# A change to a kernel

A Trainium2 kernel in Tile for eight cores. Each change is traced through the code before it is run; then its result is given, and at the end why.

## The reference

~~~python
import numpy as np
import jax
import jax.numpy as jnp
def _softmax(x, axis=-1):
    return jax.nn.softmax(x, axis=axis)
def _gelu(x):
    return jax.nn.gelu(x, approximate=True)
def _silu(x):
    return jax.nn.silu(x)
def _sigmoid(x):
    return jax.nn.sigmoid(x)
def _layernorm(x, axis=-1, eps=1e-05):
    m = jnp.mean(x, axis=axis, keepdims=True)
    v = jnp.var(x, axis=axis, keepdims=True)
    return (x - m) / jnp.sqrt(v + eps)
def _scatter_add(tgt, idx, src, axis=0):
    return tgt.at[idx].add(src)
def _segment_sum(src, seg, n):
    return jax.ops.segment_sum(src, seg, n)
kernel_name = 'mk_cond_resid_d1_seqx_r2_e96b3f'
def setup_float32(seed: int=0):
    np.random.seed(seed)
    _w = jnp.asarray
    def _rec_inputs():
        import jax
        import jax.numpy as jnp
        _rk = jax.random.key(0)
        x = -0.0003929 + 0.9999 * jax.random.normal(jax.random.fold_in(_rk, 1), (128, 128, 512), jnp.float32)
        _lenS = 128 - jax.random.randint(jax.random.fold_in(_rk, 7), (128,), 0, max(1, 128 // 4) + 1, jnp.int32)
        _lenS2 = 128 - jax.random.randint(jax.random.fold_in(_rk, 8), (128,), 0, max(1, 128 // 4) + 1, jnp.int32)
        cond_2048 = 0.00782532 + 1.00527 * jax.random.normal(jax.random.fold_in(_rk, 11), (128, 1024), jnp.float32)
        return (x, cond_2048)
    x, cond_2048 = _rec_inputs()
    def _L0_cond_setup():
        import jax, jax.numpy as jnp
        import numpy as np
        B, S, D_MODEL, D_INNER, D_STATE = (4, 2048, 512, 1024, 16)
        key = jax.random.key(0)
        ks = jax.random.split(key, 12)
        inp = {'x': jax.random.normal(ks[0], (B, S, D_MODEL), jnp.float32), 't_emb': jax.random.normal(ks[1], (B, D_INNER), jnp.float32), 'W_in': jax.random.normal(ks[2], (2 * D_INNER, D_MODEL), jnp.float32) * 0.02, 'W_conv': jax.random.normal(ks[3], (D_INNER, 1, 4), jnp.float32) * 0.1, 'b_conv': jnp.zeros((D_INNER,), jnp.float32), 'ln_g': jnp.ones((D_INNER,), jnp.float32), 'ln_b': jnp.zeros((D_INNER,), jnp.float32), 'W_xproj': jax.random.normal(ks[4], (3 * D_STATE, D_INNER), jnp.float32) * 0.02, 'W_dt': jax.random.normal(ks[5], (D_STATE, D_STATE), jnp.float32) * 0.01, 'b_dt': jax.random.uniform(ks[6], (D_STATE,), jnp.float32) * 0.1, 'A_log': jax.random.normal(ks[7], (D_STATE,), jnp.float32) * 0.1, 'D': jnp.ones((D_INNER,), jnp.float32) * 0.1, 'W_out': jax.random.normal(ks[8], (D_MODEL, D_INNER), jnp.float32) * 0.02}
        return inp
    _L0_cond_all = _L0_cond_setup()
    _L0_cond_in = {k: v for k, v in _L0_cond_all.items() if k in ('W_in', 'W_conv', 'b_conv', 'ln_g', 'ln_b', 'W_xproj', 'W_dt', 'b_dt', 'A_log', 'D', 'W_out')}
    del _L0_cond_all
    return {'x': x, 'cond_2048': cond_2048, 'L0_cond_W_in': _L0_cond_in['W_in'], 'L0_cond_W_conv': _L0_cond_in['W_conv'], 'L0_cond_b_conv': _L0_cond_in['b_conv'], 'L0_cond_ln_g': _L0_cond_in['ln_g'], 'L0_cond_ln_b': _L0_cond_in['ln_b'], 'L0_cond_W_xproj': _L0_cond_in['W_xproj'], 'L0_cond_W_dt': _L0_cond_in['W_dt'], 'L0_cond_b_dt': _L0_cond_in['b_dt'], 'L0_cond_A_log': _L0_cond_in['A_log'], 'L0_cond_D': _L0_cond_in['D'], 'L0_cond_W_out': _L0_cond_in['W_out']}
def reference_float32(x, cond_2048, L0_cond_W_in, L0_cond_W_conv, L0_cond_b_conv, L0_cond_ln_g, L0_cond_ln_b, L0_cond_W_xproj, L0_cond_W_dt, L0_cond_b_dt, L0_cond_A_log, L0_cond_D, L0_cond_W_out):
    import jax
    import jax.numpy as jnp
    def _L0_cond_ref(x, t_emb, W_in, W_conv, b_conv, ln_g, ln_b, W_xproj, W_dt, b_dt, A_log, D, W_out):
        import jax, jax.numpy as jnp
        import numpy as np
        B, S, D_MODEL, D_INNER, D_STATE = (4, 2048, 512, 1024, 16)
        d_inner = W_conv.shape[0]
        d_state = A_log.shape[0]
        xr, gate = jnp.split(x @ W_in.T, 2, axis=-1)
        xr = xr + t_emb[:, None, :]
        xc = jax.lax.conv_general_dilated(xr.transpose(0, 2, 1), W_conv, (1,), [(3, 0)], feature_group_count=d_inner, dimension_numbers=('NCH', 'OIH', 'NCH')) + b_conv[None, :, None]
        xc = jax.nn.silu(xc).transpose(0, 2, 1)
        mu = xc.mean(-1, keepdims=True)
        var = xc.var(-1, keepdims=True)
        xn = (xc - mu) / jnp.sqrt(var + 1e-05) * ln_g + ln_b
        Bm, Cm, dt = jnp.split(xn @ W_xproj.T, 3, axis=-1)
        dt = jnp.tanh(dt @ W_dt.T + b_dt) * 0.01
        A = -jnp.tanh(A_log)
        Ad = 1.0 + dt * A
        Bd = Bm * jnp.minimum(jnp.linalg.norm(xn, axis=-1, keepdims=True), 1.0)
        h0 = jnp.zeros((xn.shape[0], d_state, d_inner), xn.dtype)
        def step(h, inputs):
            ad, bd, xt, ct = inputs
            h = jnp.clip(h * ad[:, :, None] + bd[:, :, None] * xt[:, None, :], -10.0, 10.0)
            yt = jnp.einsum('bd,bdh->bh', ct, h)
            return (h, yt)
        _, ys = jax.lax.scan(step, h0, (Ad.transpose(1, 0, 2), Bd.transpose(1, 0, 2), xn.transpose(1, 0, 2), Cm.transpose(1, 0, 2)))
        y = ys.transpose(1, 0, 2) + D * xn
        return y * jax.nn.silu(gate) @ W_out.T
    x = x + _L0_cond_ref(x, cond_2048, L0_cond_W_in, L0_cond_W_conv, L0_cond_b_conv, L0_cond_ln_g, L0_cond_ln_b, L0_cond_W_xproj, L0_cond_W_dt, L0_cond_b_dt, L0_cond_A_log, L0_cond_D, L0_cond_W_out)
    return x
_drawn_inputs = setup_float32
def setup_float32(seed=0):
    import zlib
    import numpy as np
    out = dict(_drawn_inputs(seed))
    spreads = {'L0_cond_b_conv': (0.0, 0.1),
     'L0_cond_ln_g': (1.0, 0.2),
     'L0_cond_ln_b': (0.0, 0.1),
     'L0_cond_D': (0.10000000149011612, 0.6)}
    factors = {'L0_cond_W_dt': 34.564, 'L0_cond_b_dt': 27.367, 'L0_cond_A_log': 8.0}
    for name, (base, spread) in spreads.items():
        noise = np.random.default_rng([zlib.crc32(name.encode()), seed]).standard_normal(out[name].shape)
        drawn = base * np.exp(spread * noise) if base else spread * noise
        out[name] = jnp.asarray(drawn.astype(out[name].dtype))
    for name, factor in factors.items():
        out[name] = (out[name] * factor).astype(out[name].dtype)
    return out
def setup_inputs():
    return {k: jnp.asarray(v).astype(jnp.bfloat16) for k, v in setup_float32(0).items()}
def reference(**inputs):
    out = reference_float32(**{k: v.astype(jnp.float32) for k, v in inputs.items()})
    return jax.tree.map(lambda v: v.astype(jnp.bfloat16), out)
~~~

## The kernel

This version passes the check below. Lines that stand in the diff are not repeated here, as marked.

~~~python
from contextlib import ExitStack
import ml_dtypes
import numpy as np
import concourse.bass as bass
from concourse import mybir
from concourse.dve_ops import TENSOR_ADD_SAT
F32 = mybir.dt.float32
F16 = mybir.dt.float16
BF16 = mybir.dt.bfloat16
ACT = mybir.ActivationFunctionType
ALU = mybir.AluOpType
NB = 16
S = 128
DM = 512
DI = 1024
TB = 16
NK = S // TB
PREFIX = "L0_cond_"
def input_shard_spec():
    eight = ("core_a", "core_b", "hbm")
    return {"x": (eight, None, None), "cond_2048": (eight, None)}
def _constants():
    p = np.arange(128)
    j, tq, b = p // 32, (p // 8) % 4, p % 8
    t = tq * 4 + j
    dp = np.zeros((128, 4, 128), np.float16)
    for s in range(4):
        dp[(p + 32 * s) % 128, s, p] = 1
    pi = np.zeros((128, 128), np.float32)
    pi[p, t * 8 + b] = 1
    hot = np.zeros((128, 2, 16, 8), np.float32)
# ... lines 32 to 54 stand in the diff
    with ctx:
        _body(ctx, tc, nc, ins, outs)
def _body(ctx, tc, nc, ins, outs):
    x, cond = ins["x"], ins["cond_2048"]
    W = {k[len(PREFIX):]: v for k, v in ins.items() if k.startswith(PREFIX)}
# ... lines 60 to 108 stand in the diff
    wcr = cst.tile([8, 512], BF16, name="wcr")
    nc.scalar.dma_start(out=wcr[:], in_=W["W_conv"][:, :, :].rearrange("(o p) a q -> o (p a q)", p=128))
    pv = bank(BF16)
    nc.tensor.transpose(pv[:, 0:24], vrow[:], idb[0:24, 0:24])
    wcv = wcr[:].rearrange("o (p q) -> o q p", q=4)
    for q in range(4):
        nc.tensor.transpose(pv[:, 24 + 8 * q:32 + 8 * q], wcv[:, q, :], idb[0:8, 0:8])
    cvec = cst.tile([128, 56], F32, name="cvec")
    nc.vector.tensor_copy(out=cvec[:], in_=pv[:, 0:56])
    lng, lnb, bcv = cvec[:, 0:8], cvec[:, 8:16], cvec[:, 16:24]
    diagw = cst.tile([128, 8, 4, 128], F16, name="diagw")
    dg = cst.tile([128, 8, 128], F16, name="dg")
    for c in range(8):
        for q in range(4):
            nc.vector.tensor_scalar(out=diagw[:, c, q, :], in0=dp[:, 0, :], scalar1=cvec[:, 24 + q * 8 + c:25 + q * 8 + c], scalar2=None, op0=ALU.mult)
# ... lines 124 to 148 stand in the diff
    srp = bank()
    for c in range(8):
        nc.tensor.matmul(srp[:, 0:48], lhsT=ones[:], rhs=wp[:, c, 0:48], start=(c == 0), stop=(c == 7))
    for c in range(8):
        nc.tensor.matmul(srp[:, 64:112], lhsT=bB[:, c, :], rhs=wraw[:, c, :], start=(c == 0), stop=(c == 7))
    srow = cst.tile([128, 2, 48], F32, name="srow")
    nc.vector.tensor_copy(out=srow[:], in_=srp[:, 0:128].rearrange("p (a m) -> p a m", a=2)[:, :, 0:48])
    small = cst.tile([16, 2], BF16, name="small")
# ... lines 157 to 163 stand in the diff
    nc.vector.tensor_scalar(out=bda[:, 1:2], in0=bda[:, 1:2], scalar1=-0.01, scalar2=None, op0=ALU.mult)
    xr = cst.tile([128, 8, 2, 19, 8], F16, name="xr")
    half = cst.tile([128, 2], F32, name="half")
    nc.vector.memset(half[:], 0.5)
    zero16 = cst.tile([128, 16], F32, name="zero16")
    nc.vector.memset(zero16[:], 0.0)
    NW = 2
    WYs, MSs = [], []
    for i in range(NW):
        wy = cst.tile([128, 2, 16, 32], F16, name=f"wy{i}")
        nc.gpsimd.memset(wy[:], 0.0)
        WYs.append(wy)
        ms = cst.tile([128, 2, 128], F16, name=f"ms{i}")
        nc.gpsimd.memset(ms[:], 0.0)
# ... lines 178 to 194 stand in the diff
            nc.gpsimd.memset(xr[:, :, :, 0:3, :].rearrange("p c g t b -> p (c g) (t b)"), 0.0)
# ... lines 196 to 208 stand in the diff
            nc.scalar.copy(out=xr[:, cp * 2:cp * 2 + 2, :, 3:19, :].rearrange("p c g t b -> p (c g) (t b)"),
                           in_=ps[:].rearrange("p (e n) -> p e n", n=128))
            yield
        for cp in range(4):
            ps = bank()
            for a in range(2):
                c = cp * 2 + a
                for g in range(2):
                    for q in range(4):
                        nc.tensor.matmul(ps[:, a * 256 + g * 128:a * 256 + (g + 1) * 128], lhsT=diagw[:, c, q, :],
                                         rhs=xr[:, c, g, q:q + 16, :].rearrange("p (u j) b -> p j u b", j=4), start=(q == 0), stop=(q == 3))
            for a in range(2):
                c = cp * 2 + a
                nc.scalar.activation(xc[:, c, :, 96:224], ps[:, a * 256:(a + 1) * 256].rearrange("p (g n) -> p g n", g=2), ACT.Silu, bias=bcv[:, c:c + 1])
            for a in range(2):
# ... lines 224 to 229 stand in the diff
            for g in range(2):
                for c in range(8):
                    nat = xc[:, c, g, 96:224]
                    nc.tensor.matmul(psv[:, g, 0:128], lhsT=nat, rhs=nat, start=(c == 0 and g == 0), stop=(c == 7), skip_group_check=True)
                    nc.tensor.matmul(psv[:, g, 128:177], lhsT=nat, rhs=wp[:, c, :], start=False, stop=(c == 7), skip_group_check=True)
            pr = wrk.tile([128, 2, 49], F32, name="pr", tag="pr")
            nc.scalar.copy(out=pr[:], in_=psv[:, :, 128:177])
            e2 = wrk.tile([128, 2], F32, name="e2", tag="e2")
# ... lines 238 to 244 stand in the diff
            nc.vector.tensor_scalar(out=sv[:, 0, :], in0=pr[:, :, 48], scalar1=-1.0 / DI, scalar2=None, op0=ALU.mult)
            nc.vector.tensor_tensor(out=sv[:, 3, :], in0=sv[:, 0, :], in1=sv[:, 0, :], op=ALU.mult)
            nc.vector.scalar_tensor_tensor(out=sv[:, 3, :], in0=e2[:], scalar=1.0 / DI, in1=sv[:, 3, :], op0=ALU.mult, op1=ALU.subtract)
# ... lines 248 to 254 stand in the diff
            for gh in range(4):
                nc.tensor.matmul(pm[:, gh * 128:(gh + 1) * 128], lhsT=ms[:, gh // 2, :], rhs=dp[:, (4 - gh) % 4, :], start=True, stop=True)
            msT = wrk.tile([128, 512], F16, name="msT", tag="msT", bufs=1)
# ... lines 258 to 273 stand in the diff
                    nc.tensor.matmul(ps[:, c4 * 128:(c4 + 1) * 128], lhsT=xc[:, c, g, (3 - gh) * 32:(3 - gh) * 32 + 128], rhs=dg[:, c, :], start=(c4 == 0), stop=False, skip_group_check=True)
                nc.tensor.matmul(ps[:], lhsT=msT[:, gh * 128:(gh + 1) * 128], rhs=gb[:, h * 512:(h + 1) * 512], start=False, stop=True, skip_group_check=True)
# ... lines 276 to 282 stand in the diff
            for gh in range(4):
                nc.tensor.matmul(pn[:, gh // 2:gh // 2 + 1], lhsT=dp[:, gh, :], rhs=n2b[:, gh:gh + 1], start=(gh % 2 == 0), stop=(gh % 2 == 1))
            sB = wrk.tile([128, 2], F32, name="sB", tag="sB")
            nc.vector.tensor_copy(out=sB[:], in_=pn[:, 0:2])
            nc.gpsimd.tensor_tensor(out=sB[:], in0=sB[:], in1=half[:], op=ALU.pow)
            nc.vector.scalar_tensor_tensor(out=sB[:], in0=sB[:], scalar=1.0, in1=sv[:, 2, :], op0=ALU.min, op1=ALU.mult)
            t3 = wrk.tile([128, 2, 48], F32, name="t3", tag="t3")
            L = wrk.tile([128, 2, 3, 128], F16, name="L", tag="L")
            for g in range(2):
                nc.vector.scalar_tensor_tensor(out=t3[:, g, :], in0=srow[:, 0, :], scalar=sv[:, 0, g:g + 1], in1=pr[:, g, 0:48], op0=ALU.mult, op1=ALU.add)
                nc.vector.scalar_tensor_tensor(out=t3[:, g, :], in0=srow[:, 1, :], scalar=sv[:, 1, g:g + 1], in1=t3[:, g, :], op0=ALU.mult, op1=ALU.add)
                nc.vector.tensor_scalar(out=t3[:, g, 0:16], in0=t3[:, g, 0:16], scalar1=sB[:, g:g + 1], scalar2=None, op0=ALU.mult)
# ... lines 295 to 308 stand in the diff
            P = st["P"] = wrk.tile([128, 2, 16], F32, name="P", tag="P")
            for g in range(2):
                init = 1.0 if k == 0 else ST[k - 1]["P"][:, g, 15:16]
                nc.vector.tensor_tensor_scan(out=P[:, g, :], data0=av[:, g, :], data1=zero16[:], initial=init, op0=ALU.mult, op1=ALU.add)
            rP = wrk.tile([128, 2, 16], F32, name="rP", tag="rP")
            nc.vector.reciprocal(out=rP[:], in_=P[:])
            hl = st["hl"] = wrk.tile([128, 2, 2, 16], F32, name="hl", tag="hl")
            nc.gpsimd.tensor_scalar(out=hl[:, 0], in0=rP[:], scalar1=10.0, scalar2=1.0, op0=ALU.mult, op1=ALU.mult)
            nc.gpsimd.tensor_scalar(out=hl[:, 1], in0=rP[:], scalar1=-10.0, scalar2=1.0, op0=ALU.mult, op1=ALU.mult)
            BT = wrk.tile([128, 2, 16], F32, name="BT", tag="BT")
            nc.vector.tensor_tensor(out=BT[:], in0=scv[:, :, 0, :], in1=rP[:], op=ALU.mult)
# ... lines 320 to 325 stand in the diff
            for g in range(2):
# ... lines 327 to 337 stand in the diff
            wc = wrk.tile([128, 4, 128], F16, name="wc", tag="wc", bufs=1)
            nc.scalar.copy(out=wc[:].rearrange("p a b -> p (a b)"), in_=pw[:])
# ... lines 340 to 348 stand in the diff
        for gh in range(4):
# ... lines 350 to 355 stand in the diff
            hn = hp.tile([128, DI], F16, name="h", tag="h")
# ... lines 357 to 362 stand in the diff
        st = ST[k]
        st["yb"] = []
        for g in range(2):
            for h in range(2):
                gh = g * 2 + h
                ps = bank()
                nc.tensor.matmul(ps[:], lhsT=dp[:, gh, :], rhs=st["xd"][g][:, h, :], start=True, stop=False, skip_group_check=True)
                for u in range(4):
                    for j in range(4):
                        t = u * 4 + j
                        nc.tensor.matmul(ps[32 * j:32 * j + 32, :], lhsT=st["WY"][:, g, t, :], rhs=st["h"][t][g][:, h * 512:(h + 1) * 512], start=False, stop=(u == 3), skip_group_check=True)
                yb = wrk.tile([128, 512], BF16, name="yb", tag="yb", bufs=5)
# ... lines 375 to 383 stand in the diff
                ps = bank()
# ... lines 385 to 405 stand in the diff
        with tc.collective(replica_groups=[list(range(8))], shared_outs=[ev[:, :, :]], sems=1) as cc:
# ... lines 407 to 438 stand in the diff
~~~

## The check

Each version is built for the chip and then run in the instruction-level simulator with its race detector on. The run must end, and the outputs must be finite and agree with the reference within bounds. A version can fail by a data race, a semaphore race, a deadlock, NaN or inf, wrong values, a read of memory that it has not written, or a refusal by the build. The simulator fills memory that was never written with NaN and refuses most reads of bytes that still belong to an earlier tile. Tile gives a tile its slot at its first write; tiles of one tag take their slots in the order in which the code first writes them, while other ready work may be reordered; a deadlock over slots is found when the kernel is built.

## Change 1, to the kernel above

~~~diff
--- before.py
+++ after.py
@@ -32,23 +32,26 @@
     for g in range(2):
         for bb in range(8):
             hot[g * 8 + bb, g, :, bb] = 1
-    bf = lambda a: a.astype(ml_dtypes.bfloat16)
-    m48 = np.zeros((48, 48), np.float32)
+    m48 = np.zeros((128, 48), np.float32)
     m48[:32, :32] = np.eye(32)
-    rep = np.zeros((16, 128), np.float32)
-    rep[p % 16, p] = 1
-    return {
-        "dp": dp,
-        "pi": bf(pi),
-        "idb": bf(np.eye(128, dtype=np.float32)),
-        "hot": bf(hot.reshape(128, 256)),
-        "mtok": (b[:, None] == np.arange(8)).astype(np.float16),
-        "rt": (t[:, None] == np.arange(16)).astype(np.float16),
-        "mbd": ((p // 16)[:, None] == np.arange(8)).astype(np.float16),
-        "mt4": (tq[:, None] == np.arange(4)).astype(np.float16),
-        "m48": bf(m48),
-        "rep": bf(rep),
-    }
+    rep = np.zeros((128, 128), np.float32)
+    rep[p[:16], :] = (np.arange(128)[None, :] % 16 == np.arange(16)[:, None])
+    half = [
+        ("dp", dp.reshape(128, 512)),
+        ("mtok", b[:, None] == np.arange(8)),
+        ("rt", t[:, None] == np.arange(16)),
+        ("mbd", (p // 16)[:, None] == np.arange(8)),
+        ("mt4", tq[:, None] == np.arange(4)),
+    ]
+    brain = [
+        ("idb", np.eye(128)),
+        ("piT", pi.T),
+        ("pi", pi),
+        ("hot", hot.reshape(128, 256)),
+        ("m48", m48),
+        ("rep", rep),
+    ]
+    return half, brain
 def kernel(tc, ins, outs):
     nc = tc.nc
     ctx = ExitStack()
@@ -60,49 +63,68 @@
     out = outs[0]
     cst = ctx.enter_context(tc.sbuf_pool(name="cst", bufs=1))
     wrk = ctx.enter_context(tc.sbuf_pool(name="wrk", bufs=2))
-    hp = ctx.enter_context(tc.sbuf_pool(name="hp", bufs=37))
+    hp = ctx.enter_context(tc.sbuf_pool(name="hp", bufs=36))
     pu = ctx.enter_context(tc.psum_pool(name="pu", bufs=3))
     pb = ctx.enter_context(tc.psum_pool(name="pb", bufs=2))
     def bank(dtype=F32):
         return pb.tile([128, 512 if dtype == F32 else 1024], dtype, name="bank", tag="bank")
     C = {}
-    for n, a in _constants().items():
-        src = nc.inline_tensor(a, name="c_" + n)
-        dt = BF16 if a.dtype == ml_dtypes.bfloat16 else F16
-        C[n] = cst.tile(list(a.shape), dt, name="k_" + n)
-        nc.scalar.dma_start(out=C[n][:], in_=src[:])
-    dp, idb = C["dp"], C["idb"]
+    for parts, dt, npdt, nm in zip(_constants(), (F16, BF16), (np.float16, ml_dtypes.bfloat16), ("ch", "cb")):
+        arr = np.concatenate([np.asarray(v, np.float32) for _, v in parts], axis=1).astype(npdt)
+        t_ = cst.tile(list(arr.shape), dt, name="k_" + nm)
+        (nc.scalar if nm == "cb" else nc.gpsimd).dma_start(out=t_[:], in_=nc.inline_tensor(arr, name="c_" + nm)[:])
+        o = 0
+        for n, v in parts:
+            C[n] = t_[:, o:o + v.shape[1]]
+            o += v.shape[1]
+    dp = C["dp"].rearrange("p (s n) -> p s n", s=4)
+    idb = C["idb"]
     xs = []
-    xv = x[:, :, :].rearrange("(g b) (k q j) d -> k g j q b d", g=2, k=NK, j=4)
+    xdr = [nc.dram_tensor(f"xrel{k}", [2, 128, DM], BF16) for k in range(NK)]
+    def relay_x(k, engs=(nc.sync, nc.sync)):
+        if k < NK:
+            for g in range(2):
+                engs[g].dma_start(out=xdr[k][g].rearrange("(t b) d -> b t d", b=8), in_=x[g * 8:g * 8 + 8, k * TB:(k + 1) * TB, :])
     def load_x(k):
-        t_ = wrk.tile([128, 2, DM], BF16, name="x", tag="x", bufs=3)
-        for g in range(2):
-            for j in range(4):
-                for q in range(4):
-                    nc.sync.dma_start(out=t_[32 * j + 8 * q:32 * j + 8 * q + 8, g, :], in_=xv[k, g, j, q])
+        t_ = wrk.tile([128, 2, DM], BF16, name="x", tag="x", bufs=4)
+        nc.sync.dma_start(out=t_[:], in_=xdr[k][:, :, :].rearrange("g p d -> p g d"))
         xs.append(t_)
+    relay_x(0, (nc.sync, nc.scalar))
     load_x(0)
-    wtmp = ctx.enter_context(tc.sbuf_pool(name="wtmp", bufs=2))
+    relay_x(1)
     winT = cst.tile([128, 4, 2 * DI], BF16, name="winT")
     woutT = cst.tile([128, 8, DM], BF16, name="woutT")
-    def load_win(half):
-        for r2 in range(4):
-            wt = wtmp.tile([128, 2, DM], BF16, name="wt", tag="wt")
-            r = half * 8 + r2 * 2
-            nc.sync.dma_start(out=wt[:], in_=W["W_in"][r * 128:(r + 2) * 128, :].rearrange("(a p) d -> p a d", p=128))
-            pt = bank(BF16)
-            for a in range(2):
-                for kd in range(4):
-                    nc.tensor.transpose(pt[:, (kd * 2 + a) * 128:(kd * 2 + a + 1) * 128], wt[:, a, kd * 128:(kd + 1) * 128], idb[:])
-            nc.scalar.copy(out=winT[:, :, r * 128:(r + 2) * 128], in_=pt[:].rearrange("p (k c) -> p k c", k=4))
-    def load_wout():
+    WT = []
+    def fetch_win(r):
+        wt = hp.tile([128, 2, DM], BF16, name="wt", tag="h")
+        nc.sync.dma_start(out=wt[:], in_=W["W_in"][r * 128:(r + 2) * 128, :].rearrange("(a p) d -> p a d", p=128))
+        WT.append((r, wt))
+    for r in range(0, 8, 2):
+        fetch_win(r)
+    def turn_win():
+        r, wt = WT.pop(0)
+        pt = bank(BF16)
+        for a in range(2):
+            for kd in range(4):
+                nc.tensor.transpose(pt[:, (kd * 2 + a) * 128:(kd * 2 + a + 1) * 128], wt[:, a, kd * 128:(kd + 1) * 128], idb)
+        nc.scalar.copy(out=winT[:, :, r * 128:(r + 2) * 128], in_=pt[:].rearrange("p (k c) -> p k c", k=4))
+    def late_weights():
+        for r in range(8, 16, 2):
+            fetch_win(r)
+        wts = []
         for r in range(4):
-            wt = wtmp.tile([128, DI], BF16, name="wt", tag="wt")
+            wt = hp.tile([128, DI], BF16, name="wt", tag="h")
             nc.sync.dma_start(out=wt[:], in_=W["W_out"][r * 128:(r + 1) * 128, :])
+            wts.append(wt)
+        for _ in range(4):
+            turn_win()
+            yield
+        for r in range(4):
             pt = bank(BF16)
             for c in range(8):
-                nc.tensor.transpose(pt[:, c * 128:(c + 1) * 128], wt[:, c * 128:(c + 1) * 128], idb[:])
+                nc.tensor.transpose(pt[:, c * 128:(c + 1) * 128], wts[r][:, c * 128:(c + 1) * 128], idb)
             nc.scalar.copy(out=woutT[:, :, r * 128:(r + 1) * 128], in_=pt[:].rearrange("p (c m) -> p c m", c=8))
+            yield
     vrow = cst.tile([24, 128], BF16, name="vrow")
     for i, n in enumerate(("ln_g", "ln_b", "b_conv")):
         nc.scalar.dma_start(out=vrow[8 * i:8 * i + 8, :], in_=W[n][:].rearrange("(o p) -> o p", p=128))
@@ -124,25 +146,24 @@
         nc.vector.tensor_scalar(out=dg[:, c, :], in0=dp[:, 0, :], scalar1=lng[:, c:c + 1], scalar2=None, op0=ALU.mult)
     te = cst.tile([128, DI], BF16, name="te")
     nc.gpsimd.memset(te[:], 0.0)
-    nc.scalar.dma_start(out=te[0:16, :], in_=cond[:, :])
-    gb = cst.tile([128, DI], BF16, name="gb")
-    nc.gpsimd.memset(gb[:], 0.0)
-    nc.scalar.dma_start(out=gb[0:1, :], in_=W["ln_g"][:].unsqueeze(0))
-    nc.scalar.dma_start(out=gb[1:2, :], in_=W["ln_b"][:].unsqueeze(0))
+    nc.gpsimd.dma_start(out=te[0:16, :], in_=cond[:, :])
+    nc.gpsimd.dma_start(out=te[16:17, :], in_=W["ln_g"][:].unsqueeze(0))
+    nc.gpsimd.dma_start(out=te[17:18, :], in_=W["ln_b"][:].unsqueeze(0))
+    gb = te
     dbc = cst.tile([128, DI], BF16, name="dbc")
-    nc.scalar.dma_start(out=dbc[:], in_=W["D"][:].partition_broadcast(128))
-    wx = wtmp.tile([48, DI], BF16, name="wx", tag="wt")
+    nc.gpsimd.dma_start(out=dbc[:], in_=W["D"][:].partition_broadcast(128))
+    wx = hp.tile([48, DI], BF16, name="wx", tag="h")
     nc.scalar.dma_start(out=wx[:], in_=W["W_xproj"][:, :])
     nc.scalar.dma_start(out=C["m48"][32:48, 32:48], in_=W["W_dt"][:, :].rearrange("a b -> b a"), allow_slow_non_contiguous=True)
     wps = bank()
     for c in range(8):
-        nc.tensor.matmul(wps[:, c * 48:(c + 1) * 48], lhsT=wx[:, c * 128:(c + 1) * 128], rhs=C["m48"][:], start=True, stop=True)
+        nc.tensor.matmul(wps[:, c * 48:(c + 1) * 48], lhsT=wx[:, c * 128:(c + 1) * 128], rhs=C["m48"][0:48, :], start=True, stop=True)
     wraw = cst.tile([128, 8, 48], F16, name="wraw")
     nc.vector.tensor_copy(out=wraw[:], in_=wps[:, 0:384].rearrange("p (c m) -> p c m", c=8))
     wp = cst.tile([128, 8, 49], F16, name="wp")
     nc.vector.memset(wp[:], 1.0)
     nc.vector.tensor_tensor(out=wp[:, :, 0:48], in0=wraw[:], in1=lng.unsqueeze(2).to_broadcast([128, 8, 48]), op=ALU.mult)
-    bB = wtmp.tile([128, 8, 128], F16, name="bB", tag="wt")
+    bB = hp.tile([128, 8, 128], F16, name="bB", tag="h")
     nc.vector.tensor_copy(out=bB[:], in_=lnb.unsqueeze(2).to_broadcast([128, 8, 128]))
     ones = cst.tile([128, 128], F16, name="ones")
     nc.vector.memset(ones[:], 1.0)
@@ -157,7 +178,7 @@
     nc.scalar.dma_start(out=small[:, 0:1], in_=W["b_dt"][:].unsqueeze(1), allow_slow_non_contiguous=True)
     nc.scalar.dma_start(out=small[:, 1:2], in_=W["A_log"][:].unsqueeze(1), allow_slow_non_contiguous=True)
     bap = bank()
-    nc.tensor.matmul(bap[:, 0:2], lhsT=C["rep"][:], rhs=small[:], start=True, stop=True)
+    nc.tensor.matmul(bap[:, 0:2], lhsT=C["rep"][0:16, :], rhs=small[:], start=True, stop=True)
     bda = cst.tile([128, 2], F32, name="bda")
     nc.vector.tensor_copy(out=bda[:, 0:1], in_=bap[:, 0:1])
     nc.scalar.activation(bda[:, 1:2], bap[:, 1:2], ACT.Tanh)
@@ -178,17 +199,19 @@
         MSs.append(ms)
     hzero = hp.tile([128, DI], F16, name="h", tag="h")
     nc.gpsimd.memset(hzero[:], 0.0)
-    load_win(0)
+    for _ in range(4):
+        turn_win()
     ST = {}
-    def phase1(k):
+    def front(k):
         st = ST[k] = {}
         if k + 1 < NK:
             load_x(k + 1)
+        relay_x(k + 2)
         pt = bank(BF16)
         for kd in range(4):
             for g in range(2):
-                nc.tensor.transpose(pt[:, (kd * 2 + g) * 128:(kd * 2 + g + 1) * 128], xs[k][:, g, kd * 128:(kd + 1) * 128], idb[:])
-        xT = st["xT"] = wrk.tile([128, 4, 2, 128], BF16, name="xT", tag="xT", bufs=3)
+                nc.tensor.transpose(pt[:, (kd * 2 + g) * 128:(kd * 2 + g + 1) * 128], xs[k][:, g, kd * 128:(kd + 1) * 128], C["piT"])
+        xT = st["xT"] = wrk.tile([128, 4, 2, 128], BF16, name="xT", tag="xT", bufs=4)
         nc.scalar.copy(out=xT[:].rearrange("p a b c -> p (a b c)"), in_=pt[:])
         yield
         if k == 0:
@@ -196,13 +219,13 @@
         else:
             nc.gpsimd.tensor_copy(out=xr[:, :, :, 0:3, :].rearrange("p c g t b -> p (c g) (t b)"),
                                   in_=xr[:, :, :, 16:19, :].rearrange("p c g t b -> p (c g) (t b)"))
-        xc = st["xc"] = wrk.tile([128, 8, 2, 224], F16, name="xc", tag="xc", bufs=1)
+        xc = st["xc"] = wrk.tile([128, 8, 2, 224], F16, name="xc", tag="xc", bufs=2)
         for cp in range(4):
             ps = bank()
             for a in range(2):
                 c = cp * 2 + a
                 o = ps[:, a * 256:(a + 1) * 256]
-                nc.tensor.matmul(o, lhsT=te[:, c * 128:(c + 1) * 128], rhs=C["hot"][:], start=True, stop=False, skip_group_check=True)
+                nc.tensor.matmul(o, lhsT=te[:, c * 128:(c + 1) * 128], rhs=C["hot"], start=True, stop=False, skip_group_check=True)
                 for kd in range(4):
                     for g in range(2):
                         nc.tensor.matmul(o[:, g * 128:(g + 1) * 128], lhsT=winT[:, kd, c * 128:(c + 1) * 128], rhs=xT[:, kd, g, :].rearrange("p (j u b) -> p u j b", u=4, j=4), start=False, stop=(kd == 3), skip_group_check=True)
@@ -224,6 +247,9 @@
                 c = cp * 2 + a
                 nc.gpsimd.tensor_copy(out=xc[:, c, :, 0:96], in_=xc[:, c, :, 128:224])
             yield
+    def back(k):
+        st = ST[k]
+        xc = st["xc"]
         with tc.high_priority():
             ps = bank()
             psv = ps[:].rearrange("p (g n) -> p g n", g=2)
@@ -238,7 +264,6 @@
             for g in range(2):
                 junk = wrk.tile([128, 128], F32, name="junk", tag="junk", bufs=1)
                 nc.vector.tensor_tensor_reduce(out=junk[:], in0=psv[:, g, 0:128], in1=dp[:, 0, :], scale=1.0, scalar=0.0, op0=ALU.mult, op1=ALU.add, accum_out=e2[:, g:g + 1])
-        yield
         with tc.high_priority():
             sv = wrk.tile([128, 4, 2], F32, name="sv", tag="sv")
             ms = MSs[k % NW]
@@ -248,7 +273,7 @@
             nc.vector.tensor_scalar(out=sv[:, 3, :], in0=sv[:, 3, :], scalar1=0.0, scalar2=1e-5, op0=ALU.max, op1=ALU.add)
             nc.gpsimd.tensor_tensor(out=sv[:, 1, :], in0=sv[:, 3, :], in1=half[:], op=ALU.pow)
             nc.vector.reciprocal(out=sv[:, 2, :], in_=sv[:, 1, :])
-            nc.vector.tensor_copy(out=ms[:, :, 0:3], in_=sv[:, 0:3, :].rearrange("p a g -> p g a"))
+            nc.vector.tensor_copy(out=ms[:, :, 16:19], in_=sv[:, 0:3, :].rearrange("p a g -> p g a"))
         yield
         with tc.high_priority():
             pm = bank()
@@ -258,16 +283,16 @@
             nc.scalar.copy(out=msT[:], in_=pm[:])
             pr2 = bank()
             for gh in range(4):
-                nc.tensor.matmul(pr2[:, gh:gh + 1], lhsT=dp[:, (4 - gh) % 4, :], rhs=ms[:, gh // 2, 2:3], start=True, stop=True)
+                nc.tensor.matmul(pr2[:, gh:gh + 1], lhsT=dp[:, (4 - gh) % 4, :], rhs=ms[:, gh // 2, 18:19], start=True, stop=True)
             rs = wrk.tile([128, 4], F32, name="rs", tag="rs")
             nc.scalar.copy(out=rs[:], in_=pr2[:, 0:4])
         yield
-        with tc.high_priority():
-            xn = st["xn"] = [wrk.tile([128, 2, 512], F16, name=f"xn{g}", tag=f"xn{g}", bufs=2) for g in range(2)]
-            xd = st["xd"] = [wrk.tile([128, 2, 512], F16, name=f"xd{g}", tag=f"xd{g}", bufs=2) for g in range(2)]
-            n2 = wrk.tile([128, 4], F32, name="n2", tag="n2")
-            for gh in range(4):
-                g, h = gh // 2, gh % 2
+        yield
+        xn = st["xn"] = [wrk.tile([128, 2, 512], F16, name=f"xn{g}", tag=f"xn{g}", bufs=2) for g in range(2)]
+        n2 = wrk.tile([128, 4], F32, name="n2", tag="n2")
+        for gh in range(4):
+            g, h = gh // 2, gh % 2
+            with tc.high_priority():
                 ps = bank()
                 for c4 in range(4):
                     c = h * 4 + c4
@@ -276,7 +301,10 @@
                 nc.scalar.activation(xn[g][:, h, :], ps[:], ACT.Copy, scale=rs[:, gh:gh + 1])
                 jk = wrk.tile([128, 512], BF16, name="jk", tag="jk", bufs=1)
                 nc.scalar.activation(jk[:], xn[g][:, h, :], ACT.Square, accum_out=n2[:, gh:gh + 1])
-                nc.gpsimd.tensor_tensor(out=xd[g][:, h, :], in0=xn[g][:, h, :], in1=dbc[:, h * 512:(h + 1) * 512], op=ALU.mult)
+            if gh % 2:
+                yield
+        yield
+        with tc.high_priority():
             n2b = wrk.tile([128, 4], BF16, name="n2b", tag="n2b")
             nc.scalar.copy(out=n2b[:], in_=n2[:])
             pn = bank()
@@ -295,14 +323,15 @@
                 nc.vector.tensor_scalar(out=t3[:, g, 16:48], in0=t3[:, g, 16:48], scalar1=sv[:, 2, g:g + 1], scalar2=None, op0=ALU.mult)
                 nc.gpsimd.tensor_tensor(out=L[:, g, :, :].rearrange("p s (b d) -> p s b d", b=8),
                                         in0=t3[:, g, :].rearrange("p (s d) -> p s d", s=3).unsqueeze(2).to_broadcast([128, 3, 8, 16]),
-                                        in1=C["mtok"][:].unsqueeze(1).unsqueeze(3).to_broadcast([128, 3, 8, 16]), op=ALU.mult)
+                                        in1=C["mtok"].unsqueeze(1).unsqueeze(3).to_broadcast([128, 3, 8, 16]), op=ALU.mult)
+        yield
         yield
         with tc.high_priority():
             sc = bank()
             scv = sc[:, 0:96].rearrange("p (g s t) -> p g s t", g=2, s=3)
             for g in range(2):
                 for s_ in range(3):
-                    nc.tensor.matmul(scv[:, g, s_, :], lhsT=L[:, g, s_, :], rhs=C["rt"][:], start=True, stop=True)
+                    nc.tensor.matmul(scv[:, g, s_, :], lhsT=L[:, g, s_, :], rhs=C["rt"], start=True, stop=True)
             av = wrk.tile([128, 2, 16], F32, name="av", tag="av")
             nc.scalar.activation(av[:], scv[:, :, 2, :], ACT.Tanh, bias=bda[:, 0:1])
             nc.vector.tensor_scalar(out=av[:], in0=av[:], scalar1=bda[:, 1:2], scalar2=1.0, op0=ALU.mult, op1=ALU.add)
@@ -320,6 +349,7 @@
             CP = wrk.tile([128, 2, 16], F32, name="CP", tag="CP")
             nc.vector.tensor_tensor(out=CP[:], in0=scv[:, :, 1, :], in1=P[:], op=ALU.mult)
         yield
+        yield
         with tc.high_priority():
             Lt = wrk.tile([128, 2, 224], F16, name="Lt", tag="Lt")
             WY = st["WY"] = WYs[k % NW]
@@ -327,11 +357,11 @@
                 for lo, n, j0 in ((96, 4, 0), (0, 3, 1)):
                     nc.gpsimd.tensor_tensor(out=Lt[:, g, lo:lo + 32 * n].rearrange("p (j u b) -> p j u b", j=n, u=4),
                                             in0=BT[:, g, :].rearrange("p (u j) -> p j u", j=4)[:, j0:j0 + n, :].unsqueeze(3).to_broadcast([128, n, 4, 8]),
-                                            in1=C["mbd"][:].unsqueeze(1).unsqueeze(1).to_broadcast([128, n, 4, 8]), op=ALU.mult)
+                                            in1=C["mbd"].unsqueeze(1).unsqueeze(1).to_broadcast([128, n, 4, 8]), op=ALU.mult)
                 for u in range(4):
                     nc.gpsimd.tensor_tensor(out=WY[:, g, u * 4:u * 4 + 4, u * 8:u * 8 + 8],
                                             in0=CP[:, g, u * 4:u * 4 + 4].unsqueeze(2).to_broadcast([128, 4, 8]),
-                                            in1=C["mbd"][:].unsqueeze(1).to_broadcast([128, 4, 8]), op=ALU.mult)
+                                            in1=C["mbd"].unsqueeze(1).to_broadcast([128, 4, 8]), op=ALU.mult)
             pw = bank()
             for gh in range(4):
                 nc.tensor.matmul(pw[:, gh * 128:(gh + 1) * 128], lhsT=Lt[:, gh // 2, (3 - gh) * 32:(3 - gh) * 32 + 128], rhs=dp[:, 0, :], start=True, stop=True)
@@ -340,9 +370,9 @@
             WU = st["WU"] = wrk.tile([128, 4, 4, 128], F16, name="WU", tag="WU")
             for gh in range(4):
                 nc.gpsimd.tensor_tensor(out=WU[:, gh], in0=wc[:, gh, :].unsqueeze(1).to_broadcast([128, 4, 128]),
-                                        in1=C["mt4"][:].unsqueeze(2).to_broadcast([128, 4, 128]), op=ALU.mult)
-        yield
-    def scan_step(k, t):
+                                        in1=C["mt4"].unsqueeze(2).to_broadcast([128, 4, 128]), op=ALU.mult)
+        yield
+    def burst(k, t):
         st = ST[k]
         j, u = t % 4, t // 4
         us = [pu.tile([128, DI], F32, name="u", tag="u") for _ in range(2)]
@@ -350,6 +380,9 @@
             g, h = gh // 2, gh % 2
             r = 32 * ((j + gh) % 4)
             nc.tensor.matmul(us[g][:, h * 512:(h + 1) * 512], lhsT=st["WU"][r:r + 32, gh, u, :], rhs=st["xn"][g][r:r + 32, h, :], start=True, stop=True)
+        return us
+    def scan_step(k, t, us):
+        st = ST[k]
         hs = []
         for g in range(2):
             prev = hzero if (k == 0 and t == 0) else (st["h"][t - 1][g] if t else ST[k - 1]["h"][15][g])
@@ -357,6 +390,14 @@
             nc.vector.custom_op(TENSOR_ADD_SAT, out=hn[:], in0=prev[:], in1=us[g][:], s0=st["hl"][:, 0, g, t:t + 1], s1=st["hl"][:, 1, g, t:t + 1])
             hs.append(hn)
         st.setdefault("h", []).append(hs)
+    def make_xd(k):
+        st = ST[k]
+        st["xd"] = []
+        for g in range(2):
+            xd = wrk.tile([128, 2, 512], F16, name=f"xd{g}", tag=f"xd{g}", bufs=1)
+            for h in range(2):
+                nc.gpsimd.tensor_tensor(out=xd[:, h, :], in0=st["xn"][g][:, h, :], in1=dbc[:, h * 512:(h + 1) * 512], op=ALU.mult)
+            st["xd"].append(xd)
     evs = [nc.dram_tensor(f"ev{i}", [8, 128, 2 * DM], BF16) for i in range(NK)]
     ov = out[:, :, :].rearrange("(r g b) (k q j) d -> k g j q b r d", r=8, g=2, k=NK, j=4)
     def phase_y(k):
@@ -375,9 +416,9 @@
                 nc.scalar.copy(out=yb[:], in_=ps[:])
                 st["yb"].append(yb)
                 yield
+    ov = out[:, :, :].rearrange("(r g b) (k t) d -> k r g t b d", r=8, g=2, k=NK)
     def phase3(k):
         st = ST[k]
-        ot = wrk.tile([128, 2, DM], BF16, name="ot", tag="ot")
         for g in range(2):
             sg = wrk.tile([128, 2, 512], BF16, name="sg", tag="sg")
             for h in range(2):
@@ -385,21 +426,24 @@
                 for kd in range(4):
                     nc.tensor.matmul(ps[:], lhsT=st["xT"][:, kd, g, :], rhs=winT[:, kd, DI + h * 512:DI + (h + 1) * 512], start=(kd == 0), stop=(kd == 3))
                 nc.scalar.activation(sg[:, h, :], ps[:], ACT.Silu)
-                yield
-            for h in range(2):
                 yb = st["yb"][g * 2 + h]
                 nc.gpsimd.tensor_tensor(out=yb[:], in0=yb[:], in1=sg[:, h, :], op=ALU.mult)
                 yield
+        zTs = []
+        for g in range(2):
             pt = bank(BF16)
             for c in range(8):
-                nc.tensor.transpose(pt[:, c * 128:(c + 1) * 128], st["yb"][g * 2 + c // 4][:, (c % 4) * 128:(c % 4 + 1) * 128], idb[:])
+                nc.tensor.transpose(pt[:, c * 128:(c + 1) * 128], st["yb"][g * 2 + c // 4][:, (c % 4) * 128:(c % 4 + 1) * 128], C["pi"])
             zT = wrk.tile([128, 8, 128], BF16, name="zT", tag="zT")
             nc.scalar.copy(out=zT[:].rearrange("p a b -> p (a b)"), in_=pt[:])
-            yield
+            zTs.append(zT)
+            yield
+        ot = wrk.tile([128, 2, DM], BF16, name="ot", tag="ot")
+        for g in range(2):
             ps = bank()
-            nc.tensor.matmul(ps[:], lhsT=idb[:], rhs=xs[k][:, g, :], start=True, stop=False)
+            nc.tensor.matmul(ps[:], lhsT=idb, rhs=xs[k][:, g, :], start=True, stop=False)
             for c in range(8):
-                nc.tensor.matmul(ps[:], lhsT=zT[:, c, :], rhs=woutT[:, c, :], start=False, stop=(c == 7))
+                nc.tensor.matmul(ps[:], lhsT=zTs[g][:, c, :], rhs=woutT[:, c, :], start=False, stop=(c == 7))
             nc.scalar.copy(out=ot[:, g, :], in_=ps[:])
             yield
         ev = evs[k]
@@ -407,32 +451,39 @@
             (recv,) = cc.sems
             cc.remote_dma_broadcast_einops(ev[:, :, :], ot[:].rearrange("p g d -> p (g d)"), remote_sem=recv, repeat="R p f -> S R p f", strict_dest=False)
             cc.wait_inc(recv, 16, acquire=[ev[:, :, :]])
-        for g in range(2):
-            for j in range(4):
-                for q in range(4):
-                    p0 = 32 * j + 8 * q
-                    nc.sync.dma_start(out=ov[k, g, j, q], in_=ev[:, p0:p0 + 8, g * DM:(g + 1) * DM].rearrange("r b d -> b r d"))
-        yield
-    def drain(gen):
-        for _ in gen:
-            pass
-    drain(phase1(0))
-    load_win(1)
-    load_wout()
-    for k in range(NK):
-        for t in range(TB):
-            scan_step(k, t)
-        if k:
-            drain(phase_y(k - 1))
-        gens = []
-        if k + 1 < NK:
-            gens.append(phase1(k + 1))
-        gens.append(phase3(k - 1)) if k else None
+        for r in range(8):
+            for g in range(2):
+                nc.sync.dma_start(out=ov[k, r, g], in_=ev[r, :, g * DM:(g + 1) * DM].rearrange("(t b) d -> t b d", b=8))
+    def drain(*gens):
+        gens = list(gens)
         while gens:
             for g_ in list(gens):
-                try:
-                    next(g_)
-                except StopIteration:
+                if next(g_, 1) == 1:
                     gens.remove(g_)
-    drain(phase_y(NK - 1))
-    drain(phase3(NK - 1))
+    def chain(*gens):
+        for g_ in gens:
+            yield from g_
+    with tc.manual_schedule(engines={mybir.EngineType.PE}):
+        drain(front(0))
+        drain(back(0), front(1))
+        us = burst(0, 0)
+        for k in range(NK):
+            side = back(k + 1) if k + 1 < NK else iter(())
+            main = chain(late_weights() if k == 0 else chain(phase_y(k - 1), phase3(k - 1)), front(k + 2) if k + 2 < NK else iter(()))
+            n_main = (8 if k == 0 else 12) + (9 if k + 2 < NK else 0)
+            done = 0
+            for t in range(TB):
+                scan_step(k, t, us)
+                if t + 1 < TB:
+                    us = burst(k, t + 1)
+                next(side, None)
+                while done < (t + 1) * n_main / TB:
+                    next(main, None)
+                    done += 1
+                if t == 8:
+                    make_xd(k)
+            drain(side, main)
+            if k + 1 < NK:
+                us = burst(k + 1, 0)
+        drain(phase_y(NK - 1))
+        drain(phase3(NK - 1))
~~~

### Trace

1. The diff, in order.
- `_constants` returns two lists, packed into tiles `k_ch` (F16, 512+8+16+8+4 = 548 columns) and `k_cb` (BF16, 128+128+128+256+48+128 = 816 columns). `m48` and `rep` grow to 128 rows.
- `hp` goes from 37 to 36 slots and `wtmp` is gone. `wt`, `wx` and `bB` move to tag `h`.
- x is staged through DRAM tensors `xrel{k}`; `x` and `xT` get 4 slots.
- `gb` becomes `te`, with ln_g and ln_b in rows 16 and 17; `ms` columns move from 0:3 to 16:19.
- `phase1` splits into `front` (`xc` bufs=2) and `back`; `scan_step` splits into `burst` and `scan_step`. `xd` moves to `make_xd` (bufs=1).
- Transposes use `piT` and `pi`; the output DMAs use natural token order.
- A new loop runs under `manual_schedule` for PE.

2. Constants. Slices follow list order, so offsets match. Each constant is sliced from a [128, n] tile: `C["m48"][0:48, :]` meets `wx` with K=48, and `C["rep"][0:16, :]` meets `small` with K=16. `rep[i, n]` is 1 when n%16 == i, as before. The W_dt DMA into `C["m48"][32:48, 32:48]` follows the `k_cb` load in code on the same tile, so Tile orders it. The other constants occupy other columns.

3. Does sharing `te` add a wrong term? `hot` is nonzero only in rows g*8+bb, which are 0..15, so ln_g and ln_b in rows 16 and 17 meet zeros. For the other use, `pm` has `lhsT=ms`, so msT row m is `ms` column m: rows 16, 17, 18 carry sv0, sv1, sv2 and all others are zero from the memset. Rows 0..15 of cond meet zeros, row 16 gives sv0*ln_g, row 17 gives sv1*ln_b, and row 18 meets zeroed `te`. `pr2` reads `18:19`, which is sv2. The sums equal the old ones, and every `te` row is written by memset or DMA.

4. x staging. `relay_x` writes row t*8+b of `xdr[k][g]` from x[g*8+b, k*16+t], with shapes [8,16,512] on both sides. Reads come from `load_x(k)`: x0 and x1 are relayed before `front(0)` loads x1, and `front(k)` relays k+2 for `front(k+1)` to load. Is the DRAM write ordered before the read? Queue position alone would not do it: the Trainium skill's DMA page says two DMAs on one queue are not ordered and the first's semaphore must be waited for. Tile supplies that wait if it tracks these tensors. `ev`, also from `nc.dram_tensor`, is handed to `acquire=[ev[:, :, :]]` and then read by `nc.sync` DMAs that have no wait of their own, so tracking of such a tensor is what the code relies on there. This is strong evidence but not a printed proof for `xdr`; some risk remains.

5. Token order. `pi[p, t*8+b] = 1`. The TensorE page of the Trainium skill gives a transpose as in.T @ identity, so with `piT` column p of the result is natural row t*8+b of x, which restores the old p order in `xT`. In `phase3`, `pi` sends row p of `yb` to column t*8+b, so `zT` is natural. The residual `xs[k]` with `idb` is natural as well. `ev` rows then split as `(t b)`, and `ov[k, r, g]` is t b d. All agree. A permutation moves one value per output, so no precision is lost.

6. Generator counts. `front` yields 1+4+4 = 9; `late_weights` 8; `phase_y` 4; `phase3` 4+2+2 = 8. So n_main is 17 at k=0, 21 at k=1..5 and 12 at k=6,7. The collective after `phase3`'s last yield runs on the next `next(main)` or in `drain`. `back` yields 11 times: sv at 1, msT at 2, empty 3, xn at 4 and 5, empty 6, L at 7, empty 8, P at 9, empty 10, WU/WY at 11. All fit in 16 steps.

7. Is `WYs[(k+1) % 2]` overwritten before `phase_y(k-1)` reads it? The write is in the 11th `next(side)`, at t=10. `phase_y(k-1)` finishes at t=2 for 21 items, and for 12 items at t=4 ((4+1)*12/16 = 3.75, so the fourth item). Reads precede the write in code, hence Tile keeps them ahead.

8. Slots of `h`. On entering chunk k>0, 32 tiles of chunk k-1 are live and 4 slots are free, which covers t=0 and 1. At k=1, after t=0 main runs gh=0 and gh=1, so all 16 g=0 tiles are released before burst 3. At k=6, gh=0 comes after t=0, gh=1 after t=1, gh=2 after t=2, gh=3 after t=4. Step 2 needs two slots: 16 come free after gh=1, enough for steps 2..9, and gh=3 is queued after burst 5. Tile draws slots from a free pool, so a g=1 tile may take a released g=0 slot; in-order PE does not close a cycle. Chunk 0: the 8 late `wt` tiles beside at most 16 h tiles by t=7 stay under 36, and all are turned by then.

9. PSUM. `pu` takes 3*2 banks and `pb` 2, making 8. `burst(k, t+1)` needs two `u` tiles: one is free, the second waits for `scan_step(k, t)` g=0, which depends only on work earlier in code and released slots. Each `bank` is filled and consumed in code before its generator's next yield, so interleaving puts no foreign PE instruction in code between a bank's first write and its last read. In `back`, `pm` is read by the `msT` copy independently of `pr2`. No cycle.

10. Other slots. `front(k+2)` loads x(k+3) after `phase3(k-1)` in code, leaving x(k)..x(k+3), four. `xT` needs k..k+2. `xc(k+2)` reuses xc(k)'s slot after `back(k)`. `xn(k+1)` needs xn(k-1) free, last read by bursts and `make_xd(k-1)`. `make_xd(k)` at t=8 follows `phase_y(k-1)` for its single slot. `hl`, `P` and `WU` live two chunks. `yb` needs 4 of 5, and `zT` two of two. `late_weights` fills the upper half of `winT`, and `woutT`, before `phase3(0)`.

11. Space. Removed: 1 `hp` slot and `wtmp` (6144 B), half of `xd` (4096), `gb` (2048). Added: `xc` 7168, `xT` 2048, `x` 2048, constants about 200. The net is a fall of roughly 800 B.

12. Weighing. No fault was followed to a failure. The riskiest new access is the `load_x` read of `xdr[k]` just after its relay; it is closed by Tile's dependency tracking, as the `ev` read shows. Next is PE order against `h` slots at k=6, closed by gh=1 preceding scan step 2. The permuted transpose rests on in.T @ identity. The forecast is a pass, with residual doubt over DRAM tracking and a slot cycle under manual PE order.

Verdict before the run: it passes the check (chance of passing: 77 in 100).

### Result

The version passed the check.

## Why change 1 passed

A near version produced NaN or inf:

~~~text
concourse.bass_interp.WorkerFailure: Worker process crashed during simulation: 1 (exit code 1), 2 (exit code 1), 3 (exit code 1), 4 (exit code 1), 5 (exit code 1), 6 (exit code 1), 7 (exit code 1), 8 (exit code 1)
Worker 1 raised bass_rust.NonfiniteError: xrel has 131072 nan elements, 100%
(The other workers' errors are in this exception's `raised`, and on stderr.)
~~~

From that version to this one:

~~~diff
--- before.py
+++ after.py
@@ -81,17 +81,16 @@
     idb = C["idb"]
     xs = []
-    xd0 = nc.dram_tensor("xrel0", [2, 128, DM], BF16)
-    xdr = nc.dram_tensor("xrel", [NK - 1, 2, 128, DM], BF16)
-    for g in range(2):
-        (nc.sync, nc.scalar)[g].dma_start(out=xd0[g].rearrange("(t b) d -> b t d", b=8), in_=x[g * 8:g * 8 + 8, 0:TB, :])
-    def relay_x():
-        for g in range(2):
-            for b in range(8):
-                nc.gpsimd.dma_start(out=xdr[:, g, :, :].rearrange("k (t b) d -> b k t d", b=8)[b], in_=x[g * 8 + b, TB:S, :].rearrange("(k t) d -> k t d", t=TB))
+    xdr = [nc.dram_tensor(f"xrel{k}", [2, 128, DM], BF16) for k in range(NK)]
+    def relay_x(k, engs=(nc.sync, nc.sync)):
+        if k < NK:
+            for g in range(2):
+                engs[g].dma_start(out=xdr[k][g].rearrange("(t b) d -> b t d", b=8), in_=x[g * 8:g * 8 + 8, k * TB:(k + 1) * TB, :])
     def load_x(k):
         t_ = wrk.tile([128, 2, DM], BF16, name="x", tag="x", bufs=4)
-        nc.sync.dma_start(out=t_[:], in_=(xd0[:, :, :] if k == 0 else xdr[k - 1]).rearrange("g p d -> p g d"))
+        nc.sync.dma_start(out=t_[:], in_=xdr[k][:, :, :].rearrange("g p d -> p g d"))
         xs.append(t_)
+    relay_x(0, (nc.sync, nc.scalar))
     load_x(0)
+    relay_x(1)
     winT = cst.tile([128, 4, 2 * DI], BF16, name="winT")
     woutT = cst.tile([128, 8, DM], BF16, name="woutT")
@@ -208,4 +207,5 @@
         if k + 1 < NK:
             load_x(k + 1)
+        relay_x(k + 2)
         pt = bank(BF16)
         for kd in range(4):
~~~

The easiest place to break was staging x through DRAM, where every `load_x(k)` needs a relay of the same k traced before it. In the passing version `relay_x(0, (nc.sync, nc.scalar))` precedes `load_x(0)`. `relay_x(1)` precedes `front(0)`, which loads x1, and `relay_x(k + 2)` in `front(k)` writes what `front(k+1)` loads. `if k < NK` stops it after chunk 7.

The near version shows the loss. Only `xd0` was written where it was declared; the other seven chunks depended on `relay_x()`. The two hunks' line counts account for every changed line, and no removed line calls `relay_x`. An unchanged argument-less call would fail against the new `relay_x(k, ...)`. So that function was defined and not called, and `load_x(1)` read `xdr[0]` unwritten.

The message fits: 131072 = 2*128*512 is one slice of `xrel`, and it is 100% NaN, whereas all seven slices would be 917504. The message does not name the slice; the first is likely.

The deciding rule, that never-written memory is NaN, is the check's. That each DRAM write completes before its read rests on Tile's dependency tracking. The Trainium skill's DMA page says that queue order alone does not order two DMAs.

The trace in hindsight. The forecast was right. Step 4 decided it: "x0 and x1 are relayed before `front(0)` loads x1" and "`front(k)` relays k+2 for `front(k+1)` to load" are, x0 apart (the near version does write `xd0`), what the near version lacks.

Step 12's "as the `ev` read shows" is a guess: that read is held by `acquire=[ev[:, :, :]]`, which does not demonstrate tracking from one plain DMA to another.

The yield counts 9, 8, 4, 8 and 11, the item totals 17, 21 and 12, and the 8 PSUM banks recount correctly.

The pass settles, for the build and the simulator, the doubts over `xdr` ordering and a slot cycle under the manual PE order. Nothing here was run on a chip.

To carry over. When a load is rerouted through a DRAM staging tensor, check for each chunk index that a call to the writer, not just its definition, precedes the read.
